# A change to a kernel

A Trainium2 kernel in Tile for eight cores. Each change is traced through the code before it is run; then its result is given, and at the end why.

## The inputs

From the reference program:

~~~python
kernel_name = 'mk_xattn_seq_d1_seqx_r8_bf12a1'
~~~

The reference program's inputs, by name, type and shape, before any split over the cores:

~~~text
x: bfloat16 [32, 128, 128]
ctx_1024: bfloat16 [32, 120, 128]
L0_xattn_sa_wq: bfloat16 [128, 128]
L0_xattn_sa_bq: bfloat16 [128]
L0_xattn_sa_wk: bfloat16 [128, 128]
L0_xattn_sa_bk: bfloat16 [128]
L0_xattn_sa_wv: bfloat16 [128, 128]
L0_xattn_sa_bv: bfloat16 [128]
L0_xattn_sa_wo: bfloat16 [128, 128]
L0_xattn_sa_bo: bfloat16 [128]
L0_xattn_ca_wq: bfloat16 [128, 128]
L0_xattn_ca_bq: bfloat16 [128]
L0_xattn_ca_wk: bfloat16 [128, 128]
L0_xattn_ca_bk: bfloat16 [128]
L0_xattn_ca_wv: bfloat16 [128, 128]
L0_xattn_ca_bv: bfloat16 [128]
L0_xattn_ca_wo: bfloat16 [128, 128]
L0_xattn_ca_bo: bfloat16 [128]
L0_xattn_ln1_g: bfloat16 [128]
L0_xattn_ln1_b: bfloat16 [128]
L0_xattn_ln2_g: bfloat16 [128]
L0_xattn_ln2_b: bfloat16 [128]
L0_xattn_ln3_g: bfloat16 [128]
L0_xattn_ln3_b: bfloat16 [128]
L0_xattn_router_w: bfloat16 [128, 8]
L0_xattn_router_b: bfloat16 [8]
L0_xattn_e_w1: bfloat16 [8, 128, 512]
L0_xattn_e_b1: bfloat16 [8, 512]
L0_xattn_e_w2: bfloat16 [8, 512, 128]
L0_xattn_e_b2: bfloat16 [8, 128]
~~~

## The kernel

This version passes the check below.

~~~python
import numpy as np
import concourse.bass as bass
from concourse import mybir
F32 = mybir.dt.float32
BF = mybir.dt.bfloat16
ACTF = mybir.ActivationFunctionType
ALU = mybir.AluOpType
AX = mybir.AxisListType
B = 4
S = 128
SE = 120
D = 128
H = 16
HD = 8
E = 8
FF = 512
NEG = -30000.0
SCALE = float(1.0 / np.sqrt(8.0))
P0 = "L0_xattn_"
def input_shard_spec():
    ax = ("core_a", "core_b", "hbm")
    return {"x": (ax, None, None), "ctx_1024": (ax, None, None)}
def _consts():
    c = np.zeros((128, 128 + 512 + 4), np.float32)
    c[:, :128] = np.eye(128)
    k = np.arange(128)[:, None]
    q = np.arange(128)[None, :]
    m = np.where(k > q, NEG, 0.0)
    c[:, 128:640] = np.tile(m, (1, 4))
    for j in range(4):
        c[:, 640 + j] = ((np.arange(128) // 8) % 4 == j)
    return c
def kernel(tc, ins, outs):
    nc = tc.nc
    out = outs[0]
    I = {k: v for k, v in ins.items()}
    w = lambda n: I[P0 + n]
    ctab = nc.inline_tensor(_consts(), name="ctab")
    with (
        tc.sbuf_pool(name="const", bufs=1) as cp,
        tc.sbuf_pool(name="work", bufs=2) as wp,
        tc.psum_pool(name="ps", bufs=2) as psS,
        tc.psum_pool(name="pm", bufs=4) as psM,
    ):
        ct = cp.tile([128, 644], F32, name="ct")
        x_sb = cp.tile([128, B, D], BF, name="x_sb")
        c_sb = cp.tile([SE, B, D], BF, name="c_sb")
        nc.sync.dma_start(out=x_sb[:], in_=I["x"].rearrange("b t d -> t b d"))
        nc.scalar.dma_start(out=ct[:], in_=ctab[:])
        W = {}
        def ldw(n, eng):
            W[n] = cp.tile([D, D], BF, name="w_" + n)
            eng.dma_start(out=W[n][:], in_=w(n)[:, :])
        V = {}
        def ldv(n, eng):
            V[n] = cp.tile([D, 1], BF, name="v_" + n)
            eng.dma_start(out=V[n][:], in_=w(n).rearrange("(d o) -> d o", o=1), allow_slow_non_contiguous=True)
        ldw("sa_wq", nc.sync)
        ldw("sa_wk", nc.scalar)
        ldv("sa_bq", nc.gpsimd)
        ldv("sa_bk", nc.gpsimd)
        ldw("sa_wv", nc.sync)
        nc.sync.dma_start(out=c_sb[:], in_=I["ctx_1024"].rearrange("b t d -> t b d"))
        ldw("ca_wk", nc.scalar)
        ldw("ca_wv", nc.sync)
        ldv("ca_bk", nc.gpsimd)
        ldw("sa_wo", nc.sync)
        ldw("ca_wq", nc.sync)
        ldw("ca_wo", nc.sync)
        for n in ("sa_bv", "ca_bq", "ca_bv", "ln1_g", "ln1_b", "ln2_g", "ln2_b"):
            ldv(n, nc.gpsimd)
        rows = {}
        for n in ("sa_bo", "ca_bo", "ln3_g", "ln3_b"):
            rows[n] = cp.tile([1, D], BF, name="r_" + n)
            nc.sync.dma_start(out=rows[n][:], in_=w(n).rearrange("(o d) -> o d", o=1))
        rb = cp.tile([1, E], BF, name="rb")
        nc.sync.dma_start(out=rb[:], in_=w("router_b").rearrange("(o d) -> o d", o=1))
        rw = cp.tile([D, E], BF, name="rw")
        nc.sync.dma_start(out=rw[:], in_=w("router_w")[:, :])
        b1r = cp.tile([32, 128], BF, name="b1r")
        nc.sync.dma_start(out=b1r[:], in_=w("e_b1").rearrange("e (c f) -> (e c) f", f=128))
        b2r = cp.tile([E, D], BF, name="b2r")
        nc.sync.dma_start(out=b2r[:], in_=w("e_b2")[:, :])
        w1 = cp.tile([D, E, FF], BF, name="w1")
        w2 = cp.tile([128, E, 4, D], BF, name="w2")
        for h in range(2):
            es = slice(h * 4, h * 4 + 4)
            nc.sync.dma_start(out=w1[:, es, :], in_=w("e_w1")[es].rearrange("e d f -> d e f"))
            nc.sync.dma_start(out=w2[:, es, :, :], in_=w("e_w2")[es].rearrange("e (c f) d -> f e c d", f=128))
        ident = cp.tile([128, 128], BF, name="ident")
        nc.vector.tensor_copy(ident[:], ct[:, 0:128])
        negm = cp.tile([128, 512], BF, name="negm")
        nc.vector.tensor_copy(negm[:], ct[:, 128:640])
        ones_r = cp.tile([1, 128], BF, name="ones_r")
        nc.vector.memset(ones_r[:], 1.0)
        nhalf = cp.tile([128, B], F32, name="nhalf")
        nc.vector.memset(nhalf[:], -0.5)
        ebase = cp.tile([128, B * E], F32, name="ebase")
        nc.vector.memset(ebase[:], float(np.e))
        b1p = psM.tile([128, 32], BF, name="b1p", tag="m")
        nc.tensor.transpose(b1p[:], b1r[:], ident[0:32, 0:32])
        b1c = cp.tile([128, 32], F32, name="b1c")
        nc.vector.tensor_copy(b1c[:], b1p[:])
        def bcast_row(n):
            ps = psM.tile([128, 128], F32, name="bcp", tag="m")
            nc.tensor.matmul(ps[:], lhsT=ones_r[:], rhs=rows[n][:], start=True, stop=True)
            t = cp.tile([128, 128], F32, name="bc_" + n)
            nc.vector.tensor_copy(t[:], ps[:])
            return t
        g3 = bcast_row("ln3_g")
        b3 = bcast_row("ln3_b")
        def bias_row(pre):
            ps = psM.tile([1, 128], F32, name="brp", tag="m")
            nc.tensor.matmul(ps[:], lhsT=V[pre + "_bv"][:], rhs=W[pre + "_wo"][:], start=True, stop=True)
            t = cp.tile([1, 128], BF, name="br_" + pre)
            nc.vector.tensor_tensor(t[:], ps[:], rows[pre + "_bo"][:], ALU.add)
            return t
        def to_T(src, n, name):
            ps = psM.tile([128, B, n], BF, name="tps", tag="m")
            for b in range(B):
                nc.tensor.transpose(ps[:, b, :], src[:, b, :], ident[0:n, 0:n])
            t = cp.tile([128, B, n], BF, name=name)
            nc.vector.tensor_copy(t[:], ps[:])
            return t
        def proj_T(wt, bias, xT, n, name):
            ps = psM.tile([128, B * n], F32, name="pps", tag="m")
            nc.tensor.matmul(ps[:], lhsT=wt[:], rhs=xT.rearrange("d b n -> d (b n)"), start=True, stop=True)
            t = cp.tile([128, B * n], BF, name=name)
            nc.vector.tensor_scalar(t[:], ps[:], bias[:], None, ALU.add)
            return t
        def mask_q(qT, name):
            t = cp.tile([128, 4, B * S], BF, name=name)
            for j in range(4):
                nc.vector.tensor_scalar(t[:, j, :], qT[:], ct[:, 640 + j : 641 + j], None, ALU.mult)
            return t
        def vproj(srcT, wt, n, name):
            t = cp.tile([n, B, H, 9], BF, name=name)
            nc.gpsimd.memset(t[:], 1.0)
            ps = psM.tile([n, B, D], F32, name="vps", tag="m")
            for b in range(B):
                nc.tensor.matmul(ps[:, b, :], lhsT=srcT[:, b, :], rhs=wt[:], start=True, stop=True)
            for b in range(B):
                nc.vector.tensor_copy(t[:, b, :, 0:8], ps[:, b, :].rearrange("p (h e) -> p h e", e=8))
            return t
        def attn_batch(b, qm, kT, va, n, causal, wo, brow, xT, y_ps):
            PT = wp.tile([n, H, S], BF, name="PT")
            for g2 in range(2):
                ps = psS.tile([n, 2, 4 * S], F32, name="sc", tag="s")
                for gg in range(2):
                    if causal:
                        nc.tensor.matmul(ps[:, gg, :], lhsT=ident[:], rhs=negm[:], start=True, stop=False)
                for gg in range(2):
                    g = g2 * 2 + gg
                    r = slice(32 * g, 32 * g + 32)
                    nc.tensor.matmul(
                        ps[:, gg, :], lhsT=kT[r, b * n : (b + 1) * n], rhs=qm[r, :, b * S : (b + 1) * S],
                        start=not causal, stop=True, tile_position=(32 * g, 0),
                    )
                nc.scalar.activation(
                    PT[:, g2 * 8 : g2 * 8 + 8, :].rearrange("p h q -> p (h q)"),
                    ps.rearrange("p g c -> p (g c)"), ACTF.Exp, scale=SCALE)
            o_ps = psM.tile([128, H, 9], F32, name="o_ps", tag="m")
            for h in range(H):
                nc.tensor.matmul(o_ps[:, h, :], lhsT=PT[:, h, :], rhs=va[:, b, h, :], start=True, stop=True)
            rz = wp.tile([128, H, 1], F32, name="rz")
            nc.vector.reciprocal(rz[:], o_ps[:, :, 8:9])
            o_sb = wp.tile([128, H, HD], BF, name="o_sb")
            nc.vector.tensor_tensor(o_sb[:], o_ps[:, :, 0:8], rz.to_broadcast([128, H, HD]), ALU.mult)
            oT_ps = psM.tile([128, 128], BF, name="oT_ps", tag="m")
            nc.tensor.transpose(oT_ps[:], o_sb.rearrange("p h e -> p (h e)"), ident[:])
            oT = wp.tile([128, 128], BF, name="oT")
            nc.vector.tensor_copy(oT[:], oT_ps[:])
            y_ps = psM.tile([128, D], F32, name="y_ps", tag="m")
            nc.tensor.matmul(y_ps[:], lhsT=xT[:, b, :], rhs=ident[:], start=True, stop=False)
            nc.tensor.matmul(y_ps[:], lhsT=ones_r[:], rhs=brow[:], start=False, stop=False)
            nc.tensor.matmul(y_ps[:], lhsT=oT[:], rhs=wo[:], start=False, stop=True)
            return y_ps
        def stats(y, name):
            st = wp.tile([128, 6], F32, name="st")
            nc.vector.bn_stats(st[:], y)
            mv = wp.tile([128, 2], F32, name="mv")
            nc.vector.bn_aggr(mv[:], st[:])
            ve = wp.tile([128, 1], F32, name="ve")
            nc.gpsimd.tensor_scalar(ve[:], mv[:, 1:2], 1e-5, None, ALU.add)
            rs = wp.tile([128, 1], F32, name="rs")
            nc.gpsimd.tensor_tensor(rs[:], ve[:], nhalf[:, 0:1], ALU.pow)
            return mv, rs
        def ln_T(y_ps, g, bb, dst):
            mv, rs = stats(y_ps[:], "l")
            n_sb = wp.tile([128, D], BF, name="n_sb")
            nc.vector.tensor_scalar(n_sb[:], y_ps[:], mv[:, 0:1], rs[:], ALU.subtract, ALU.mult)
            t_ps = psM.tile([128, 128], BF, name="nT_ps", tag="m")
            nc.tensor.transpose(t_ps[:], n_sb[:], ident[:])
            nc.vector.tensor_scalar(dst, t_ps[:], g[:], bb[:], ALU.mult, ALU.add)
        xT = to_T(x_sb, S, "xT")
        qT = proj_T(W["sa_wq"], V["sa_bq"], xT, S, "qT")
        kT = proj_T(W["sa_wk"], V["sa_bk"], xT, S, "kT")
        qm = mask_q(qT, "qm")
        va = vproj(xT, W["sa_wv"], S, "va")
        brow1 = bias_row("sa")
        x1T = cp.tile([128, B, S], BF, name="x1T")
        for b in range(B):
            y = attn_batch(b, qm, kT, va, S, True, W["sa_wo"], brow1, xT, None)
            ln_T(y, V["ln1_g"], V["ln1_b"], x1T[:, b, :])
        cT = to_T(c_sb, SE, "cT")
        k2T = proj_T(W["ca_wk"], V["ca_bk"], cT, SE, "k2T")
        va2 = vproj(cT, W["ca_wv"], SE, "va2")
        brow2 = bias_row("ca")
        q2T = cp.tile([128, B * S], BF, name="q2T")
        q2m = cp.tile([128, 4, B * S], BF, name="q2m")
        x2T = cp.tile([128, B, S], BF, name="x2T")
        for b in range(B):
            bs = slice(b * S, (b + 1) * S)
            ps = psM.tile([128, S], F32, name="q2ps", tag="m")
            nc.tensor.matmul(ps[:], lhsT=W["ca_wq"][:], rhs=x1T[:, b, :], start=True, stop=True)
            nc.vector.tensor_scalar(q2T[:, bs], ps[:], V["ca_bq"][:], None, ALU.add)
            for j in range(4):
                nc.vector.tensor_scalar(q2m[:, j, bs], q2T[:, bs], ct[:, 640 + j : 641 + j], None, ALU.mult)
            y = attn_batch(b, q2m, k2T, va2, SE, False, W["ca_wo"], brow2, x1T, None)
            ln_T(y, V["ln2_g"], V["ln2_b"], x2T[:, b, :])
        lg_ps = psM.tile([128, B, E], F32, name="lg_ps", tag="m")
        for b in range(B):
            nc.tensor.matmul(lg_ps[:, b, :], lhsT=x2T[:, b, :], rhs=rw[:], start=True, stop=False)
            nc.tensor.matmul(lg_ps[:, b, :], lhsT=ones_r[:], rhs=rb[:], start=False, stop=True)
        lg = wp.tile([128, B, E], F32, name="lg")
        nc.vector.tensor_copy(lg[:], lg_ps[:])
        m8 = wp.tile([128, B, 8], F32, name="m8")
        for b in range(B):
            nc.vector.max(m8[:, b, :], lg[:, b, :])
        sh = wp.tile([128, B, E], F32, name="sh")
        nc.vector.tensor_tensor(sh[:], lg[:], m8[:, :, 0:1].to_broadcast([128, B, E]), ALU.subtract)
        sel = wp.tile([128, B, E], F32, name="sel")
        nc.vector.tensor_tensor(sel[:], lg[:], m8[:, :, 1:2].to_broadcast([128, B, E]), ALU.is_ge)
        ex = wp.tile([128, B, E], F32, name="ex")
        eb = ebase.rearrange("p (b e) -> p b e", e=E)
        nc.gpsimd.tensor_tensor(ex[:], eb, sh[:], ALU.pow)
        zr = wp.tile([128, B, 1], F32, name="zr")
        nc.vector.tensor_reduce(zr[:], ex[:], axis=AX.X, op=ALU.add)
        rzr = wp.tile([128, B, 1], F32, name="rzr")
        nc.vector.reciprocal(rzr[:], zr[:])
        pm = wp.tile([128, B, E], F32, name="pm")
        nc.vector.scalar_tensor_tensor(pm[:], ex[:], -1.0, rzr.to_broadcast([128, B, E]), ALU.add, ALU.mult)
        e2 = wp.tile([128, B, E], F32, name="e2")
        nc.gpsimd.tensor_tensor(e2[:], eb, pm[:], ALU.pow)
        e2s = wp.tile([128, B, E], F32, name="e2s")
        nc.vector.tensor_tensor(e2s[:], e2[:], sel[:], ALU.mult)
        zz = wp.tile([128, B, 1], F32, name="zz")
        nc.vector.tensor_reduce(zz[:], e2s[:], axis=AX.X, op=ALU.add)
        rzz = wp.tile([128, B, 1], F32, name="rzz")
        nc.vector.reciprocal(rzz[:], zz[:])
        cw = wp.tile([128, B, E], F32, name="cw")
        nc.vector.tensor_tensor(cw[:], e2s[:], rzz.to_broadcast([128, B, E]), ALU.mult)
        cwb = wp.tile([128, B, E], BF, name="cwb")
        nc.vector.tensor_copy(cwb[:], cw[:])
        cT_ps = psM.tile([E, B, 128], BF, name="cT_ps", tag="m")
        for b in range(B):
            nc.tensor.transpose(cT_ps[:, b, :], cwb[:, b, :], ident[:])
        cTs = wp.tile([E, B, 128], BF, name="cTs")
        nc.vector.tensor_copy(cTs[:], cT_ps[:])
        acc = cp.tile([128, B, D], F32, name="acc")
        a_ps = psM.tile([128, B, D], F32, name="a_ps", tag="m")
        for b in range(B):
            nc.tensor.matmul(a_ps[:, b, :], lhsT=x2T[:, b, :], rhs=ident[:], start=True, stop=False)
            nc.tensor.matmul(a_ps[:, b, :], lhsT=cTs[:, b, :], rhs=b2r[:], start=False, stop=True)
        nc.vector.tensor_copy(acc[:], a_ps[:])
        for e in range(E):
            hT = wp.tile([128, 4, B * S], BF, name="hT")
            for f2 in range(2):
                h_ps = psS.tile([128, 2, B * S], F32, name="h_ps", tag="s")
                for ff in range(2):
                    f = f2 * 2 + ff
                    nc.tensor.matmul(h_ps[:, ff, :], lhsT=w1[:, e, f * 128 : (f + 1) * 128],
                                     rhs=x2T.rearrange("d b n -> d (b n)"), start=True, stop=True)
                    nc.scalar.activation(hT[:, f, :], h_ps[:, ff, :], ACTF.Gelu, bias=b1c[:, e * 4 + f : e * 4 + f + 1])
            e_ps = psM.tile([128, B, D], F32, name="e_ps", tag="m")
            for b in range(B):
                for f in range(4):
                    nc.tensor.matmul(e_ps[:, b, :], lhsT=hT[:, f, b * S : (b + 1) * S], rhs=w2[:, e, f, :],
                                     start=(f == 0), stop=(f == 3))
            for b in range(B):
                nc.vector.scalar_tensor_tensor(acc[:, b, :], e_ps[:, b, :], cw[:, b, e : e + 1], acc[:, b, :],
                                               ALU.mult, ALU.add)
        mine = cp.tile([128, B * D], BF, name="mine")
        every = cp.tile([128, 8, B * D], BF, name="every")
        for b in range(B):
            mv, rs = stats(acc[:, b, :], "f")
            t = wp.tile([128, D], F32, name="t3")
            nc.vector.scalar_tensor_tensor(t[:], acc[:, b, :], mv[:, 0:1], g3[:], ALU.subtract, ALU.mult)
            nc.vector.scalar_tensor_tensor(mine[:, b * D : (b + 1) * D], t[:], rs[:], b3[:], ALU.mult, ALU.add)
        with tc.collective(replica_groups=[list(range(8))], shared_outs=[every[:]], sems=1) as cc:
            (recv,) = cc.sems
            inc = cc.remote_dma_broadcast_einops(every[:], mine[:], remote_sem=recv, repeat="R p f -> S p R f")
            cc.wait_inc(recv, inc, acquire=[every[:]])
        nc.sync.dma_start(out=out.rearrange("(r b) t d -> t r b d", r=8), in_=every.rearrange("p r (b d) -> p r b d", b=B))
~~~

## The check

Each version is built for the chip and then run in the instruction-level simulator with its race detector on. The run must end, and the outputs must be finite and agree with the reference within bounds. A version can fail by a data race, a semaphore race, a deadlock, NaN or inf, wrong values, a read of memory that it has not written, or a refusal by the build. The simulator fills memory that was never written with NaN and refuses most reads of bytes that still belong to an earlier tile. Tile gives a tile its slot at its first write; tiles of one tag take their slots in the order in which the code first writes them, while other ready work may be reordered; a deadlock over slots is found when the kernel is built. The race detector takes semaphore waits and drains, with what follows from them, as order. Queue order serves between TensorE's matmuls and transposes, except in the row-tile case below; on another engine it does not order a compute instruction's write after an earlier compute instruction's read, whatever the distance. It also counts as data races, when nothing orders them, two engines on one PSUM bank and 32-partition quadrant, reads included; two matmuls from different row tiles of one tiling mode into one bank and quadrant; and two Pool instructions in which different Q7 cores both read or both write the same 16 partitions, the cores being counted from each operand's start partition. A wait on an engine's compute instruction covers its earlier compute instructions. Most reads of SBUF or PSUM bytes last written under another tensor's name are refused, padding included.

## Change 1, to the kernel above

~~~diff
--- before.py
+++ after.py
@@ -1,4 +1,5 @@
 import numpy as np
+import ml_dtypes
 import concourse.bass as bass
 from concourse import mybir
 F32 = mybir.dt.float32
@@ -14,65 +15,65 @@
 HD = 8
 E = 8
 FF = 512
-NEG = -30000.0
 SCALE = float(1.0 / np.sqrt(8.0))
 P0 = "L0_xattn_"
 def input_shard_spec():
     ax = ("core_a", "core_b", "hbm")
     return {"x": (ax, None, None), "ctx_1024": (ax, None, None)}
-def _consts():
-    c = np.zeros((128, 128 + 512 + 4), np.float32)
-    c[:, :128] = np.eye(128)
+def _masks():
+    c = np.zeros((128, 128 + 512), np.float32)
     k = np.arange(128)[:, None]
     q = np.arange(128)[None, :]
-    m = np.where(k > q, NEG, 0.0)
-    c[:, 128:640] = np.tile(m, (1, 4))
+    c[:, 0:128] = k <= q
     for j in range(4):
-        c[:, 640 + j] = ((np.arange(128) // 8) % 4 == j)
-    return c
+        c[:, 128 + 128 * j : 256 + 128 * j] = (((np.arange(128) // 8) % 4) == j)[:, None]
+    return c.astype(ml_dtypes.bfloat16)
 def kernel(tc, ins, outs):
     nc = tc.nc
     out = outs[0]
-    I = {k: v for k, v in ins.items()}
-    w = lambda n: I[P0 + n]
-    ctab = nc.inline_tensor(_consts(), name="ctab")
+    w = lambda n: ins[P0 + n]
+    id_d = nc.inline_tensor(np.eye(128).astype(ml_dtypes.bfloat16), name="id_d")
+    mk_d = nc.inline_tensor(_masks(), name="mk_d")
     with (
         tc.sbuf_pool(name="const", bufs=1) as cp,
-        tc.sbuf_pool(name="work", bufs=2) as wp,
+        tc.sbuf_pool(name="work", bufs=3) as wp,
         tc.psum_pool(name="ps", bufs=2) as psS,
-        tc.psum_pool(name="pm", bufs=4) as psM,
+        tc.psum_pool(name="pm", bufs=1) as psM,
     ):
-        ct = cp.tile([128, 644], F32, name="ct")
-        x_sb = cp.tile([128, B, D], BF, name="x_sb")
-        c_sb = cp.tile([SE, B, D], BF, name="c_sb")
-        nc.sync.dma_start(out=x_sb[:], in_=I["x"].rearrange("b t d -> t b d"))
-        nc.scalar.dma_start(out=ct[:], in_=ctab[:])
-        W = {}
+        W, V, rows = {}, {}, {}
         def ldw(n, eng):
             W[n] = cp.tile([D, D], BF, name="w_" + n)
             eng.dma_start(out=W[n][:], in_=w(n)[:, :])
-        V = {}
         def ldv(n, eng):
             V[n] = cp.tile([D, 1], BF, name="v_" + n)
             eng.dma_start(out=V[n][:], in_=w(n).rearrange("(d o) -> d o", o=1), allow_slow_non_contiguous=True)
+        def ldr(n, eng):
+            rows[n] = cp.tile([1, D], BF, name="r_" + n)
+            eng.dma_start(out=rows[n][:], in_=w(n).rearrange("(o d) -> o d", o=1))
+        x_sb = cp.tile([128, B, D], BF, name="x_sb")
+        c_sb = cp.tile([SE, B, D], BF, name="c_sb")
+        ident = cp.tile([128, 128], BF, name="ident")
+        mk = cp.tile([128, 640], BF, name="mk")
+        xr = ins["x"].rearrange("b t d -> t b d")
+        nc.sync.dma_start(out=x_sb[:, 0:2, :], in_=xr[:, 0:2, :])
+        nc.scalar.dma_start(out=ident[:], in_=id_d[:])
+        ldv("sa_bk", nc.gpsimd)
+        ldv("sa_bq", nc.gpsimd)
+        ldw("sa_wk", nc.scalar)
         ldw("sa_wq", nc.sync)
-        ldw("sa_wk", nc.scalar)
-        ldv("sa_bq", nc.gpsimd)
-        ldv("sa_bk", nc.gpsimd)
+        nc.sync.dma_start(out=x_sb[:, 2:4, :], in_=xr[:, 2:4, :])
+        nc.sync.dma_start(out=mk[:], in_=mk_d[:])
         ldw("sa_wv", nc.sync)
-        nc.sync.dma_start(out=c_sb[:], in_=I["ctx_1024"].rearrange("b t d -> t b d"))
-        ldw("ca_wk", nc.scalar)
+        ldw("sa_wo", nc.sync)
+        for n in ("sa_bv", "ln1_g", "ln1_b", "ca_bk", "ca_bq", "ca_bv", "ln2_g", "ln2_b"):
+            ldv(n, nc.gpsimd)
+        ldr("sa_bo", nc.sync)
+        nc.sync.dma_start(out=c_sb[:], in_=ins["ctx_1024"].rearrange("b t d -> t b d"))
+        ldw("ca_wk", nc.sync)
         ldw("ca_wv", nc.sync)
-        ldv("ca_bk", nc.gpsimd)
-        ldw("sa_wo", nc.sync)
         ldw("ca_wq", nc.sync)
         ldw("ca_wo", nc.sync)
-        for n in ("sa_bv", "ca_bq", "ca_bv", "ln1_g", "ln1_b", "ln2_g", "ln2_b"):
-            ldv(n, nc.gpsimd)
-        rows = {}
-        for n in ("sa_bo", "ca_bo", "ln3_g", "ln3_b"):
-            rows[n] = cp.tile([1, D], BF, name="r_" + n)
-            nc.sync.dma_start(out=rows[n][:], in_=w(n).rearrange("(o d) -> o d", o=1))
+        ldr("ca_bo", nc.sync)
         rb = cp.tile([1, E], BF, name="rb")
         nc.sync.dma_start(out=rb[:], in_=w("router_b").rearrange("(o d) -> o d", o=1))
         rw = cp.tile([D, E], BF, name="rw")
@@ -81,214 +82,272 @@
         nc.sync.dma_start(out=b1r[:], in_=w("e_b1").rearrange("e (c f) -> (e c) f", f=128))
         b2r = cp.tile([E, D], BF, name="b2r")
         nc.sync.dma_start(out=b2r[:], in_=w("e_b2")[:, :])
+        ldr("ln3_g", nc.sync)
+        ldr("ln3_b", nc.sync)
         w1 = cp.tile([D, E, FF], BF, name="w1")
         w2 = cp.tile([128, E, 4, D], BF, name="w2")
         for h in range(2):
             es = slice(h * 4, h * 4 + 4)
             nc.sync.dma_start(out=w1[:, es, :], in_=w("e_w1")[es].rearrange("e d f -> d e f"))
             nc.sync.dma_start(out=w2[:, es, :, :], in_=w("e_w2")[es].rearrange("e (c f) d -> f e c d", f=128))
-        ident = cp.tile([128, 128], BF, name="ident")
-        nc.vector.tensor_copy(ident[:], ct[:, 0:128])
-        negm = cp.tile([128, 512], BF, name="negm")
-        nc.vector.tensor_copy(negm[:], ct[:, 128:640])
+        one1 = cp.tile([1, 1], F32, name="one1")
+        nc.vector.memset(one1[:], 1.0)
+        scr = cp.tile([1, 1], F32, name="scr")
+        nc.scalar.activation(scr[:], one1[:], ACTF.Exp)
         ones_r = cp.tile([1, 128], BF, name="ones_r")
         nc.vector.memset(ones_r[:], 1.0)
         nhalf = cp.tile([128, B], F32, name="nhalf")
         nc.vector.memset(nhalf[:], -0.5)
-        ebase = cp.tile([128, B * E], F32, name="ebase")
-        nc.vector.memset(ebase[:], float(np.e))
-        b1p = psM.tile([128, 32], BF, name="b1p", tag="m")
+        m01 = mk[:, 0:128]
+        hm = mk[:, 128:640].rearrange("p (j q) -> p j q", j=4)
+        va = cp.tile([S, B, H, 9], BF, name="va")
+        nc.gpsimd.memset(va[:], 1.0)
+        va2 = cp.tile([SE, B, H, 9], BF, name="va2")
+        nc.gpsimd.memset(va2[:], 1.0)
+        def bias_row(pre):
+            ps = psM.tile([1, 128], F32, name="brp", tag="q")
+            nc.tensor.matmul(ps[:], lhsT=V[pre + "_bv"][:], rhs=W[pre + "_wo"][:], start=True, stop=True)
+            t = cp.tile([1, 128], BF, name="br_" + pre)
+            nc.vector.tensor_tensor(t[:], ps[:], rows[pre + "_bo"][:], ALU.add)
+            return t
+        def attn(b, qT, km, va, n, causal, wo, brow, xT):
+            PT = wp.tile([n, H, S], BF, name="PT")
+            sc = [psS.tile([n, 2, 4, S], F32, name="sc", tag="s") for _ in range(2)]
+            for j in range(4):
+                for g in range(4):
+                    r = slice(32 * g, 32 * g + 32)
+                    nc.tensor.matmul(sc[g // 2][:, g % 2, j, :], lhsT=km[r, j, b * n : (b + 1) * n], rhs=qT[r, :],
+                                     start=True, stop=True, tile_position=(32 * g, 0))
+            for g2 in range(2):
+                hs = PT[:, g2 * 8 : g2 * 8 + 8, :]
+                nc.scalar.activation(hs.rearrange("p h q -> p (h q)"), sc[g2].rearrange("p g j q -> p (g j q)"),
+                                     ACTF.Exp, scale=SCALE)
+                if causal:
+                    if g2 == 0:
+                        nc.gpsimd.affine_select(out=hs, in_=hs, pattern=[[0, 8], [1, S]], compare_op=ALU.is_ge,
+                                                fill=0.0, base=0, channel_multiplier=-1)
+                    else:
+                        nc.vector.tensor_tensor(hs, hs, m01.unsqueeze(1).to_broadcast([128, 8, S]), ALU.mult)
+            o_ps = psM.tile([128, H, 9], F32, name="o_ps", tag="o")
+            for h in range(H):
+                nc.tensor.matmul(o_ps[:, h, :], lhsT=PT[:, h, :], rhs=va[:, b, h, :], start=True, stop=True)
+            rz = wp.tile([128, H, 1], F32, name="rz")
+            nc.vector.reciprocal(rz[:], o_ps[:, :, 8:9])
+            o_sb = wp.tile([128, H, HD], BF, name="o_sb")
+            nc.vector.tensor_tensor(o_sb[:], o_ps[:, :, 0:8], rz.to_broadcast([128, H, HD]), ALU.mult)
+            oT_ps = psM.tile([128, 128], BF, name="oT_ps", tag="t")
+            nc.tensor.transpose(oT_ps[:], o_sb.rearrange("p h e -> p (h e)"), ident[:])
+            oT = wp.tile([128, 128], BF, name="oT")
+            nc.vector.tensor_copy(oT[:], oT_ps[:])
+            y_ps = psM.tile([128, D], F32, name="y_ps", tag="y")
+            nc.tensor.matmul(y_ps[:], lhsT=xT, rhs=ident[:], start=True, stop=False)
+            nc.tensor.matmul(y_ps[:], lhsT=ones_r[:], rhs=brow[:], start=False, stop=False)
+            nc.tensor.matmul(y_ps[:], lhsT=oT[:], rhs=wo[:], start=False, stop=True)
+            return y_ps
+        def ln_T(y_ps, g, bb, dst):
+            st = wp.tile([128, 6], F32, name="st")
+            nc.vector.bn_stats(st[:], y_ps[:])
+            mv = wp.tile([128, 2], F32, name="mv")
+            nc.vector.bn_aggr(mv[:], st[:])
+            ve = wp.tile([128, 1], F32, name="ve")
+            nc.gpsimd.tensor_scalar(ve[:], mv[:, 1:2], 1e-5, None, ALU.add)
+            rs = wp.tile([128, 1], F32, name="rs")
+            nc.gpsimd.tensor_tensor(rs[:], ve[:], nhalf[:, 0:1], ALU.pow)
+            n_sb = wp.tile([128, D], BF, name="n_sb")
+            nc.vector.tensor_scalar(n_sb[:], y_ps[:], mv[:, 0:1], rs[:], ALU.subtract, ALU.mult)
+            t_ps = psM.tile([128, 128], BF, name="nT_ps", tag="t")
+            nc.tensor.transpose(t_ps[:], n_sb[:], ident[:])
+            nc.vector.tensor_scalar(dst, t_ps[:], g[:], bb[:], ALU.mult, ALU.add)
+        xT = cp.tile([128, B, S], BF, name="xT")
+        kT = cp.tile([128, B, S], BF, name="kT")
+        qT = cp.tile([128, B, S], BF, name="qT")
+        km = cp.tile([128, 4, B * S], BF, name="km")
+        for hf in range(2):
+            bs = slice(2 * hf, 2 * hf + 2)
+            tp = psM.tile([128, 2, S], BF, name="xtp", tag="t")
+            for i in range(2):
+                nc.tensor.transpose(tp[:, i, :], x_sb[:, 2 * hf + i, :], ident[:])
+            nc.scalar.copy(xT[:, bs, :], tp[:])
+            kp = psM.tile([128, 2, S], F32, name="kp", tag="q")
+            nc.tensor.matmul(kp[:], lhsT=W["sa_wk"][:], rhs=xT[:, bs, :], start=True, stop=True)
+            nc.scalar.activation(kT[:, bs, :], kp[:], ACTF.Identity, bias=V["sa_bk"][:])
+            qp = psM.tile([128, 2, S], F32, name="qp", tag="y")
+            nc.tensor.matmul(qp[:], lhsT=W["sa_wq"][:], rhs=xT[:, bs, :], start=True, stop=True)
+            nc.vector.tensor_scalar(qT[:, bs, :], qp[:], V["sa_bq"][:], None, ALU.add)
+            for i in range(2):
+                b = 2 * hf + i
+                nc.vector.tensor_tensor(km[:, :, b * S : (b + 1) * S], kT[:, b, :].unsqueeze(1).to_broadcast([128, 4, S]),
+                                        hm, ALU.mult)
+        vp = psM.tile([S, B, D], F32, name="vp", tag="o")
+        for b in range(B):
+            nc.tensor.matmul(vp[:, b, :], lhsT=xT[:, b, :], rhs=W["sa_wv"][:], start=True, stop=True)
+        for b in range(B):
+            nc.vector.tensor_copy(va[:, b, :, 0:8], vp[:, b, :].rearrange("p (h e) -> p h e", e=8))
+        brow1 = bias_row("sa")
+        x1T = cp.tile([128, B, S], BF, name="x1T")
+        for b in range(2):
+            y = attn(b, qT[:, b, :], km, va, S, True, W["sa_wo"], brow1, xT[:, b, :])
+            ln_T(y, V["ln1_g"], V["ln1_b"], x1T[:, b, :])
+        cT = cp.tile([128, B, SE], BF, name="cT")
+        tp = psM.tile([128, B, SE], BF, name="ctp", tag="q")
+        for b in range(B):
+            nc.tensor.transpose(tp[:, b, :], c_sb[:, b, :], ident[0:SE, 0:SE])
+        nc.vector.tensor_copy(cT[:], tp[:])
+        k2T = cp.tile([128, B * SE], BF, name="k2T")
+        kp = psM.tile([128, B * SE], F32, name="k2p", tag="q")
+        nc.tensor.matmul(kp[:], lhsT=W["ca_wk"][:], rhs=cT.rearrange("d b n -> d (b n)"), start=True, stop=True)
+        nc.vector.tensor_scalar(k2T[:], kp[:], V["ca_bk"][:], None, ALU.add)
+        km2 = cp.tile([128, 4, B * SE], BF, name="km2")
+        for j in range(4):
+            nc.vector.tensor_tensor(km2[:, j, :].rearrange("p (b n) -> p b n", b=B),
+                                    k2T.rearrange("p (b n) -> p b n", b=B),
+                                    hm[:, j : j + 1, 0:SE].to_broadcast([128, B, SE]), ALU.mult)
+        vp = psM.tile([SE, B, D], F32, name="v2p", tag="q")
+        for b in range(B):
+            nc.tensor.matmul(vp[:, b, :], lhsT=cT[:, b, :], rhs=W["ca_wv"][:], start=True, stop=True)
+        nc.vector.tensor_copy(va2[:, :, :, 0:8], vp.rearrange("p b (h e) -> p b h e", e=8))
+        brow2 = bias_row("ca")
+        for b in range(2, 4):
+            y = attn(b, qT[:, b, :], km, va, S, True, W["sa_wo"], brow1, xT[:, b, :])
+            ln_T(y, V["ln1_g"], V["ln1_b"], x1T[:, b, :])
+        x2T = cp.tile([128, B, S], BF, name="x2T")
+        for b in range(B):
+            ps = psM.tile([128, S], F32, name="q2ps", tag="q")
+            nc.tensor.matmul(ps[:], lhsT=W["ca_wq"][:], rhs=x1T[:, b, :], start=True, stop=True)
+            q2T = wp.tile([128, S], BF, name="q2T")
+            nc.vector.tensor_scalar(q2T[:], ps[:], V["ca_bq"][:], None, ALU.add)
+            y = attn(b, q2T, km2, va2, SE, False, W["ca_wo"], brow2, x1T[:, b, :])
+            ln_T(y, V["ln2_g"], V["ln2_b"], x2T[:, b, :])
+        b1p = psM.tile([128, 32], BF, name="b1p", tag="q")
         nc.tensor.transpose(b1p[:], b1r[:], ident[0:32, 0:32])
         b1c = cp.tile([128, 32], F32, name="b1c")
         nc.vector.tensor_copy(b1c[:], b1p[:])
         def bcast_row(n):
-            ps = psM.tile([128, 128], F32, name="bcp", tag="m")
+            ps = psM.tile([128, 128], F32, name="bcp", tag="q")
             nc.tensor.matmul(ps[:], lhsT=ones_r[:], rhs=rows[n][:], start=True, stop=True)
             t = cp.tile([128, 128], F32, name="bc_" + n)
             nc.vector.tensor_copy(t[:], ps[:])
             return t
         g3 = bcast_row("ln3_g")
         b3 = bcast_row("ln3_b")
-        def bias_row(pre):
-            ps = psM.tile([1, 128], F32, name="brp", tag="m")
-            nc.tensor.matmul(ps[:], lhsT=V[pre + "_bv"][:], rhs=W[pre + "_wo"][:], start=True, stop=True)
-            t = cp.tile([1, 128], BF, name="br_" + pre)
-            nc.vector.tensor_tensor(t[:], ps[:], rows[pre + "_bo"][:], ALU.add)
-            return t
-        def to_T(src, n, name):
-            ps = psM.tile([128, B, n], BF, name="tps", tag="m")
-            for b in range(B):
-                nc.tensor.transpose(ps[:, b, :], src[:, b, :], ident[0:n, 0:n])
-            t = cp.tile([128, B, n], BF, name=name)
-            nc.vector.tensor_copy(t[:], ps[:])
-            return t
-        def proj_T(wt, bias, xT, n, name):
-            ps = psM.tile([128, B * n], F32, name="pps", tag="m")
-            nc.tensor.matmul(ps[:], lhsT=wt[:], rhs=xT.rearrange("d b n -> d (b n)"), start=True, stop=True)
-            t = cp.tile([128, B * n], BF, name=name)
-            nc.vector.tensor_scalar(t[:], ps[:], bias[:], None, ALU.add)
-            return t
-        def mask_q(qT, name):
-            t = cp.tile([128, 4, B * S], BF, name=name)
-            for j in range(4):
-                nc.vector.tensor_scalar(t[:, j, :], qT[:], ct[:, 640 + j : 641 + j], None, ALU.mult)
-            return t
-        def vproj(srcT, wt, n, name):
-            t = cp.tile([n, B, H, 9], BF, name=name)
-            nc.gpsimd.memset(t[:], 1.0)
-            ps = psM.tile([n, B, D], F32, name="vps", tag="m")
-            for b in range(B):
-                nc.tensor.matmul(ps[:, b, :], lhsT=srcT[:, b, :], rhs=wt[:], start=True, stop=True)
-            for b in range(B):
-                nc.vector.tensor_copy(t[:, b, :, 0:8], ps[:, b, :].rearrange("p (h e) -> p h e", e=8))
-            return t
-        def attn_batch(b, qm, kT, va, n, causal, wo, brow, xT, y_ps):
-            PT = wp.tile([n, H, S], BF, name="PT")
-            for g2 in range(2):
-                ps = psS.tile([n, 2, 4 * S], F32, name="sc", tag="s")
-                for gg in range(2):
-                    if causal:
-                        nc.tensor.matmul(ps[:, gg, :], lhsT=ident[:], rhs=negm[:], start=True, stop=False)
-                for gg in range(2):
-                    g = g2 * 2 + gg
-                    r = slice(32 * g, 32 * g + 32)
-                    nc.tensor.matmul(
-                        ps[:, gg, :], lhsT=kT[r, b * n : (b + 1) * n], rhs=qm[r, :, b * S : (b + 1) * S],
-                        start=not causal, stop=True, tile_position=(32 * g, 0),
-                    )
-                nc.scalar.activation(
-                    PT[:, g2 * 8 : g2 * 8 + 8, :].rearrange("p h q -> p (h q)"),
-                    ps.rearrange("p g c -> p (g c)"), ACTF.Exp, scale=SCALE)
-            o_ps = psM.tile([128, H, 9], F32, name="o_ps", tag="m")
-            for h in range(H):
-                nc.tensor.matmul(o_ps[:, h, :], lhsT=PT[:, h, :], rhs=va[:, b, h, :], start=True, stop=True)
-            rz = wp.tile([128, H, 1], F32, name="rz")
-            nc.vector.reciprocal(rz[:], o_ps[:, :, 8:9])
-            o_sb = wp.tile([128, H, HD], BF, name="o_sb")
-            nc.vector.tensor_tensor(o_sb[:], o_ps[:, :, 0:8], rz.to_broadcast([128, H, HD]), ALU.mult)
-            oT_ps = psM.tile([128, 128], BF, name="oT_ps", tag="m")
-            nc.tensor.transpose(oT_ps[:], o_sb.rearrange("p h e -> p (h e)"), ident[:])
-            oT = wp.tile([128, 128], BF, name="oT")
-            nc.vector.tensor_copy(oT[:], oT_ps[:])
-            y_ps = psM.tile([128, D], F32, name="y_ps", tag="m")
-            nc.tensor.matmul(y_ps[:], lhsT=xT[:, b, :], rhs=ident[:], start=True, stop=False)
-            nc.tensor.matmul(y_ps[:], lhsT=ones_r[:], rhs=brow[:], start=False, stop=False)
-            nc.tensor.matmul(y_ps[:], lhsT=oT[:], rhs=wo[:], start=False, stop=True)
-            return y_ps
-        def stats(y, name):
-            st = wp.tile([128, 6], F32, name="st")
-            nc.vector.bn_stats(st[:], y)
-            mv = wp.tile([128, 2], F32, name="mv")
-            nc.vector.bn_aggr(mv[:], st[:])
-            ve = wp.tile([128, 1], F32, name="ve")
-            nc.gpsimd.tensor_scalar(ve[:], mv[:, 1:2], 1e-5, None, ALU.add)
-            rs = wp.tile([128, 1], F32, name="rs")
-            nc.gpsimd.tensor_tensor(rs[:], ve[:], nhalf[:, 0:1], ALU.pow)
-            return mv, rs
-        def ln_T(y_ps, g, bb, dst):
-            mv, rs = stats(y_ps[:], "l")
-            n_sb = wp.tile([128, D], BF, name="n_sb")
-            nc.vector.tensor_scalar(n_sb[:], y_ps[:], mv[:, 0:1], rs[:], ALU.subtract, ALU.mult)
-            t_ps = psM.tile([128, 128], BF, name="nT_ps", tag="m")
-            nc.tensor.transpose(t_ps[:], n_sb[:], ident[:])
-            nc.vector.tensor_scalar(dst, t_ps[:], g[:], bb[:], ALU.mult, ALU.add)
-        xT = to_T(x_sb, S, "xT")
-        qT = proj_T(W["sa_wq"], V["sa_bq"], xT, S, "qT")
-        kT = proj_T(W["sa_wk"], V["sa_bk"], xT, S, "kT")
-        qm = mask_q(qT, "qm")
-        va = vproj(xT, W["sa_wv"], S, "va")
-        brow1 = bias_row("sa")
-        x1T = cp.tile([128, B, S], BF, name="x1T")
-        for b in range(B):
-            y = attn_batch(b, qm, kT, va, S, True, W["sa_wo"], brow1, xT, None)
-            ln_T(y, V["ln1_g"], V["ln1_b"], x1T[:, b, :])
-        cT = to_T(c_sb, SE, "cT")
-        k2T = proj_T(W["ca_wk"], V["ca_bk"], cT, SE, "k2T")
-        va2 = vproj(cT, W["ca_wv"], SE, "va2")
-        brow2 = bias_row("ca")
-        q2T = cp.tile([128, B * S], BF, name="q2T")
-        q2m = cp.tile([128, 4, B * S], BF, name="q2m")
-        x2T = cp.tile([128, B, S], BF, name="x2T")
-        for b in range(B):
-            bs = slice(b * S, (b + 1) * S)
-            ps = psM.tile([128, S], F32, name="q2ps", tag="m")
-            nc.tensor.matmul(ps[:], lhsT=W["ca_wq"][:], rhs=x1T[:, b, :], start=True, stop=True)
-            nc.vector.tensor_scalar(q2T[:, bs], ps[:], V["ca_bq"][:], None, ALU.add)
-            for j in range(4):
-                nc.vector.tensor_scalar(q2m[:, j, bs], q2T[:, bs], ct[:, 640 + j : 641 + j], None, ALU.mult)
-            y = attn_batch(b, q2m, k2T, va2, SE, False, W["ca_wo"], brow2, x1T, None)
-            ln_T(y, V["ln2_g"], V["ln2_b"], x2T[:, b, :])
-        lg_ps = psM.tile([128, B, E], F32, name="lg_ps", tag="m")
-        for b in range(B):
-            nc.tensor.matmul(lg_ps[:, b, :], lhsT=x2T[:, b, :], rhs=rw[:], start=True, stop=False)
-            nc.tensor.matmul(lg_ps[:, b, :], lhsT=ones_r[:], rhs=rb[:], start=False, stop=True)
-        lg = wp.tile([128, B, E], F32, name="lg")
-        nc.vector.tensor_copy(lg[:], lg_ps[:])
-        m8 = wp.tile([128, B, 8], F32, name="m8")
-        for b in range(B):
-            nc.vector.max(m8[:, b, :], lg[:, b, :])
-        sh = wp.tile([128, B, E], F32, name="sh")
-        nc.vector.tensor_tensor(sh[:], lg[:], m8[:, :, 0:1].to_broadcast([128, B, E]), ALU.subtract)
-        sel = wp.tile([128, B, E], F32, name="sel")
-        nc.vector.tensor_tensor(sel[:], lg[:], m8[:, :, 1:2].to_broadcast([128, B, E]), ALU.is_ge)
-        ex = wp.tile([128, B, E], F32, name="ex")
-        eb = ebase.rearrange("p (b e) -> p b e", e=E)
-        nc.gpsimd.tensor_tensor(ex[:], eb, sh[:], ALU.pow)
-        zr = wp.tile([128, B, 1], F32, name="zr")
-        nc.vector.tensor_reduce(zr[:], ex[:], axis=AX.X, op=ALU.add)
-        rzr = wp.tile([128, B, 1], F32, name="rzr")
-        nc.vector.reciprocal(rzr[:], zr[:])
-        pm = wp.tile([128, B, E], F32, name="pm")
-        nc.vector.scalar_tensor_tensor(pm[:], ex[:], -1.0, rzr.to_broadcast([128, B, E]), ALU.add, ALU.mult)
-        e2 = wp.tile([128, B, E], F32, name="e2")
-        nc.gpsimd.tensor_tensor(e2[:], eb, pm[:], ALU.pow)
-        e2s = wp.tile([128, B, E], F32, name="e2s")
-        nc.vector.tensor_tensor(e2s[:], e2[:], sel[:], ALU.mult)
-        zz = wp.tile([128, B, 1], F32, name="zz")
-        nc.vector.tensor_reduce(zz[:], e2s[:], axis=AX.X, op=ALU.add)
-        rzz = wp.tile([128, B, 1], F32, name="rzz")
-        nc.vector.reciprocal(rzz[:], zz[:])
-        cw = wp.tile([128, B, E], F32, name="cw")
-        nc.vector.tensor_tensor(cw[:], e2s[:], rzz.to_broadcast([128, B, E]), ALU.mult)
-        cwb = wp.tile([128, B, E], BF, name="cwb")
-        nc.vector.tensor_copy(cwb[:], cw[:])
-        cT_ps = psM.tile([E, B, 128], BF, name="cT_ps", tag="m")
-        for b in range(B):
-            nc.tensor.transpose(cT_ps[:, b, :], cwb[:, b, :], ident[:])
-        cTs = wp.tile([E, B, 128], BF, name="cTs")
-        nc.vector.tensor_copy(cTs[:], cT_ps[:])
+        x2f = x2T.rearrange("d b (n) -> d (b n)")
+        def tk(src, i):
+            return src[:, (i // 2) * 256 + (i % 2) : (i // 2) * 256 + 256 : 2]
         acc = cp.tile([128, B, D], F32, name="acc")
-        a_ps = psM.tile([128, B, D], F32, name="a_ps", tag="m")
-        for b in range(B):
-            nc.tensor.matmul(a_ps[:, b, :], lhsT=x2T[:, b, :], rhs=ident[:], start=True, stop=False)
-            nc.tensor.matmul(a_ps[:, b, :], lhsT=cTs[:, b, :], rhs=b2r[:], start=False, stop=True)
-        nc.vector.tensor_copy(acc[:], a_ps[:])
-        for e in range(E):
-            hT = wp.tile([128, 4, B * S], BF, name="hT")
-            for f2 in range(2):
-                h_ps = psS.tile([128, 2, B * S], F32, name="h_ps", tag="s")
-                for ff in range(2):
-                    f = f2 * 2 + ff
+        cw = cp.tile([128, B, E], F32, name="cw")
+        def router(hf):
+            s0 = 2 * hf
+            lg_ps = psM.tile([128, 2, E], F32, name="lg_ps", tag="q")
+            for i in range(2):
+                nc.tensor.matmul(lg_ps[:, i, :], lhsT=tk(x2f, s0 + i), rhs=rw[:], start=True, stop=False)
+                nc.tensor.matmul(lg_ps[:, i, :], lhsT=ones_r[:], rhs=rb[:], start=False, stop=True)
+            lg = wp.tile([128, 2, E], F32, name="lg")
+            nc.vector.tensor_copy(lg[:], lg_ps[:])
+            m8 = wp.tile([128, 2, 8], F32, name="m8")
+            for i in range(2):
+                nc.vector.max(m8[:, i, :], lg[:, i, :])
+            bc = [128, 2, E]
+            sh = wp.tile(bc, F32, name="sh")
+            nc.vector.tensor_tensor(sh[:], lg[:], m8[:, :, 0:1].to_broadcast(bc), ALU.subtract)
+            sel = wp.tile(bc, F32, name="sel")
+            nc.vector.tensor_tensor(sel[:], lg[:], m8[:, :, 1:2].to_broadcast(bc), ALU.is_ge)
+            th = wp.tile(bc, F32, name="th")
+            nc.scalar.activation(th[:], sh[:], ACTF.Tanh, scale=0.5)
+            den = wp.tile(bc, F32, name="den")
+            nc.vector.tensor_scalar(den[:], th[:], -1.0, 1.0, ALU.mult, ALU.add)
+            rden = wp.tile(bc, F32, name="rden")
+            nc.vector.reciprocal(rden[:], den[:])
+            ex = wp.tile(bc, F32, name="ex")
+            nc.vector.scalar_tensor_tensor(ex[:], th[:], 1.0, rden[:], ALU.add, ALU.mult)
+            zr = wp.tile([128, 2, 1], F32, name="zr")
+            nc.vector.tensor_reduce(zr[:], ex[:], axis=AX.X, op=ALU.add)
+            rzr = wp.tile([128, 2, 1], F32, name="rzr")
+            nc.vector.reciprocal(rzr[:], zr[:])
+            pm = wp.tile(bc, F32, name="pm")
+            nc.vector.scalar_tensor_tensor(pm[:], ex[:], -1.0, rzr.to_broadcast(bc), ALU.add, ALU.mult)
+            t2 = wp.tile(bc, F32, name="t2")
+            nc.scalar.activation(t2[:], pm[:], ACTF.Tanh, scale=0.5)
+            den2 = wp.tile(bc, F32, name="den2")
+            nc.vector.tensor_scalar(den2[:], t2[:], -1.0, 1.0, ALU.mult, ALU.add)
+            rden2 = wp.tile(bc, F32, name="rden2")
+            nc.vector.reciprocal(rden2[:], den2[:])
+            e2 = wp.tile(bc, F32, name="e2")
+            nc.vector.scalar_tensor_tensor(e2[:], t2[:], 1.0, rden2[:], ALU.add, ALU.mult)
+            e2s = wp.tile(bc, F32, name="e2s")
+            nc.vector.tensor_tensor(e2s[:], e2[:], sel[:], ALU.mult)
+            zz = wp.tile([128, 2, 1], F32, name="zz")
+            nc.vector.tensor_reduce(zz[:], e2s[:], axis=AX.X, op=ALU.add)
+            rzz = wp.tile([128, 2, 1], F32, name="rzz")
+            nc.vector.reciprocal(rzz[:], zz[:])
+            nc.vector.tensor_tensor(cw[:, s0 : s0 + 2, :], e2s[:], rzz.to_broadcast(bc), ALU.mult)
+            cwb = wp.tile(bc, BF, name="cwb")
+            nc.vector.tensor_copy(cwb[:], cw[:, s0 : s0 + 2, :])
+            cT_ps = psM.tile([E, 2, 128], BF, name="cT_ps", tag="q")
+            for i in range(2):
+                nc.tensor.transpose(cT_ps[:, i, :], cwb[:, i, :], ident[:])
+            cTs = wp.tile([E, 2, 128], BF, name="cTs")
+            nc.vector.tensor_copy(cTs[:], cT_ps[:])
+            a_ps = psM.tile([128, 2, D], F32, name="a_ps", tag="t")
+            for i in range(2):
+                nc.tensor.matmul(a_ps[:, i, :], lhsT=tk(x2f, s0 + i), rhs=ident[:], start=True, stop=False)
+                nc.tensor.matmul(a_ps[:, i, :], lhsT=cTs[:, i, :], rhs=b2r[:], start=False, stop=True)
+            nc.vector.tensor_copy(acc[:, s0 : s0 + 2, :], a_ps[:])
+        mine = cp.tile([128, B, D], BF, name="mine")
+        cnt = [0]
+        def item(e, s0, ns):
+            nt = ns * 128
+            hT = wp.tile([128, 4, nt], BF, name="hT")
+            fpt = 1024 // nt
+            for f2 in range(4 // fpt):
+                h_ps = psS.tile([128, fpt, nt], F32, name="h_ps", tag="s")
+                for ff in range(fpt):
+                    f = f2 * fpt + ff
                     nc.tensor.matmul(h_ps[:, ff, :], lhsT=w1[:, e, f * 128 : (f + 1) * 128],
-                                     rhs=x2T.rearrange("d b n -> d (b n)"), start=True, stop=True)
+                                     rhs=x2f[:, s0 * 128 : s0 * 128 + nt], start=True, stop=True)
                     nc.scalar.activation(hT[:, f, :], h_ps[:, ff, :], ACTF.Gelu, bias=b1c[:, e * 4 + f : e * 4 + f + 1])
-            e_ps = psM.tile([128, B, D], F32, name="e_ps", tag="m")
-            for b in range(B):
+            e_ps = psM.tile([128, ns, D], F32, name="e_ps", tag="oy"[cnt[0] % 2])
+            cnt[0] += 1
+            for i in range(ns):
                 for f in range(4):
-                    nc.tensor.matmul(e_ps[:, b, :], lhsT=hT[:, f, b * S : (b + 1) * S], rhs=w2[:, e, f, :],
+                    nc.tensor.matmul(e_ps[:, i, :], lhsT=tk(hT[:, f, :], i), rhs=w2[:, e, f, :],
                                      start=(f == 0), stop=(f == 3))
-            for b in range(B):
-                nc.vector.scalar_tensor_tensor(acc[:, b, :], e_ps[:, b, :], cw[:, b, e : e + 1], acc[:, b, :],
-                                               ALU.mult, ALU.add)
-        mine = cp.tile([128, B * D], BF, name="mine")
-        every = cp.tile([128, 8, B * D], BF, name="every")
-        for b in range(B):
-            mv, rs = stats(acc[:, b, :], "f")
-            t = wp.tile([128, D], F32, name="t3")
-            nc.vector.scalar_tensor_tensor(t[:], acc[:, b, :], mv[:, 0:1], g3[:], ALU.subtract, ALU.mult)
-            nc.vector.scalar_tensor_tensor(mine[:, b * D : (b + 1) * D], t[:], rs[:], b3[:], ALU.mult, ALU.add)
-        with tc.collective(replica_groups=[list(range(8))], shared_outs=[every[:]], sems=1) as cc:
-            (recv,) = cc.sems
-            inc = cc.remote_dma_broadcast_einops(every[:], mine[:], remote_sem=recv, repeat="R p f -> S p R f")
-            cc.wait_inc(recv, inc, acquire=[every[:]])
-        nc.sync.dma_start(out=out.rearrange("(r b) t d -> t r b d", r=8), in_=every.rearrange("p r (b d) -> p r b d", b=B))
+            for i in range(ns):
+                a = acc[:, s0 + i, :]
+                nc.vector.scalar_tensor_tensor(a, e_ps[:, i, :], cw[:, s0 + i, e : e + 1], a, ALU.mult, ALU.add)
+        def ln3(hf):
+            s0 = 2 * hf
+            mv = wp.tile([128, 2, 2], F32, name="mv3")
+            for i in range(2):
+                st = wp.tile([128, 6], F32, name="st3")
+                nc.vector.bn_stats(st[:], acc[:, s0 + i, :])
+                nc.vector.bn_aggr(mv[:, i, :], st[:])
+            ve = wp.tile([128, 2, 1], F32, name="ve3")
+            nc.gpsimd.tensor_scalar(ve[:], mv[:, :, 1:2], 1e-5, None, ALU.add)
+            rs = wp.tile([128, 2, 1], F32, name="rs3")
+            nc.gpsimd.tensor_tensor(rs[:], ve[:], nhalf[:, 0:2].unsqueeze(2), ALU.pow)
+            for i in range(2):
+                t = wp.tile([128, D], F32, name="t3")
+                nc.vector.scalar_tensor_tensor(t[:], acc[:, s0 + i, :], mv[:, i, 0:1], g3[:], ALU.subtract, ALU.mult)
+                nc.vector.scalar_tensor_tensor(mine[:, s0 + i, :], t[:], rs[:, i, :], b3[:], ALU.mult, ALU.add)
+        every = [cp.tile([128, 8, 2 * D], BF, name="every%d" % h) for h in range(2)]
+        def send(hf):
+            m = mine[:, 2 * hf : 2 * hf + 2, :].rearrange("p i d -> p (i d)")
+            with tc.collective(replica_groups=[list(range(8))], shared_outs=[every[hf][:]], sems=1) as cc:
+                (recv,) = cc.sems
+                inc = cc.remote_dma_broadcast_einops(every[hf][:], m, remote_sem=recv, repeat="R p f -> S p R f")
+                cc.wait_inc(recv, inc, acquire=[every[hf][:]])
+            o = out.rearrange("(r c b) (q i) d -> c b q r (i d)", r=8, c=2, b=2, i=2)
+            for b in range(2):
+                nc.sync.dma_start(out=o[hf, b], in_=every[hf][b * 64 : b * 64 + 64])
+        router(0)
+        item(0, 0, 2)
+        item(1, 0, 2)
+        router(1)
+        for e in range(2, 8):
+            item(e, 0, 4)
+        ln3(0)
+        send(0)
+        item(0, 2, 2)
+        item(1, 2, 2)
+        ln3(1)
+        send(1)
~~~

### Trace

1. Hunks in order.
- Constants: `_consts` becomes `_masks` ([128, 640], bf16), and the identity gets its own inline tensor.
- Pools: `work` goes to 3 bufs. `pm` goes to 1 buf with tags q, o, t, y.
- Loads: reordered, `x` in two halves, `ldr` helper, `ident` and `mk` by DMA.
- Attention: K is masked instead of Q, the causal mask comes after Exp, and scores loop j outside g.
- The self-attention K and Q projections run in halves. Cross-attention preparation sits between self-attention batches 1 and 2.
- Tail: tokens are taken with step 2 (`tk`). Router, experts 0 and 1, final norm and collective are split in two. `pow` in the router becomes Tanh.

2. Masks. `c[:, 0:128] = k <= q` is [128, 128]. Columns 128 to 639 hold four blocks, block j being 1 where `(p // 8) % 4 == j`. `mk` is [128, 640] bf16, so its DMA needs no cast; `ident` likewise. `m01` and `hm` are views of `mk`, written whole by one DMA.

3. Does PSUM fit? `sc` is [n, 2, 4, 128] F32, 4096 B, two banks; two slots make four. Tag q's largest are `v2p` at 4·128·4 = 2048 B and `k2p` at 480·4 = 1920 B. Tag o holds `vp` and `e_ps` at 2048 B. Tag t holds `a_ps` at 1024 B. Tag y holds `qp` at 1024 B and `e_ps` at 2048 B. That is 4 + 4 = 8 banks, exactly the eight that exist.

4. Do different row tiles meet in one bank? The write is `sc[g // 2][:, g % 2, j, :]`, with j occupying 512 B. g=0 takes the first tile's bank 0, g=1 its bank 1, g=2 and g=3 the second tile's banks 0 and 1. Each bank is written only by row group g, at j = 0, 1, 2, 3 on columns 0, 128, 256, 384. The Trainium skill on PSUM says two row tiles in one bank and quadrant collide; here row group and bank correspond one to one. A later `sc` in the same slot follows the Exp that read the earlier one.

5. Does `start=True` per j spoil a sum? Each is a complete single matmul. Clearing the bank's bits keeps the data of earlier columns, so nothing is lost.

6. Head order. PT index `g2*8 + (g%2)*4 + j` equals 4g + j. Rows 32g to 32g+31 masked by block j leave dims 8(4g+j) to 8(4g+j)+7, which is head 4g+j. Masking K instead of Q gives the same product. `km[r, j, b*n:(b+1)*n]` has n=128; `km2` is [128, 4, 480] with n=120, and b=3 ends at 480.

7. Causal selection. `affine_select` evaluates 0·h + 1·q − p ≥ 0 on `hs`, keeping k ≤ q, for heads 0 to 7. Heads 8 to 15 are multiplied by `m01` broadcast over 8 heads. Both agree with the old mask. Operands are SBUF, legal for Pool. Exp is now unmasked, so could inf·0 arise? Scores carry scale 0.354 and unmasked ones were already exponentiated without a maximum; upper-triangle scores come from the same kind of dot product, so finite values are expected. Each instruction works in place with equal element positions.

8. Activation with a bf16 bias: `bias=V["sa_bk"][:]`. The old kernel gave ACT an F32 bias only, so this is a new form. The Trainium skill on activation tables says per-partition SBUF pointers and bf16 or fp32 operands work; it does not forbid this dtype. Some doubt remains about a builder check.

9. Halves of projection. At hf=0, `xtp` (t) receives two transposes, ScalarE copies, `kp` (q) and `qp` (y) are produced, and `km` is filled for b=0 and 1. At hf=1 the same slots wait for their readers, all of which come earlier in the code. `km` regions for b=0..3 are all written before their reading batch. `va` is set to 1 before columns 0:8 are overwritten, so column 8 stays one; `va2` likewise on 120 partitions.

10. Can one-slot tags deadlock? In attn the order is o, t, y, then t again in `ln_T`. `oT_ps` is read by the `oT` copy before `nT_ps` needs t. `y_ps` is read by `bn_stats` and the `n_sb` op, neither needing another y. Between batches 1 and 2 tag q carries `ctp`, `k2p`, `v2p`, `brp` in turn, each evacuated at once. In `router`, `lg_ps` is copied before `cT_ps` takes q; `a_ps` holds t while it needs only `cTs`, whose copy depends on q. `item` alternates o and y through `cnt`. No cycle appears.

11. Interleaved groups. `a_ps` i=0 starts with an x2T product and ends with `cTs`. If i=1's start were moved between them, the first sum would be lost. Both write one bank of one tensor, so their written order on TensorE holds; nothing calls for that swap.

12. `h_ps` with nt=256: fpt = 4, [128, 4, 256], so ff=0 and 1 share a bank. Gelu of ff=0 reads while the ff=1 matmul could write. Both access one tensor, and same-bank pairs of two engines within a tensor are serialised by the generated dependencies. With nt=512, fpt = 2 and each ff has a bank. Both forms are 4096 B; `hT` slots take the larger size.

13. Token permutation. `tk(x2f, i)` gives 0:256:2, 1:256:2, 256:512:2, 257:512:2, 128 columns each. Row p of slot 2c+i is flat token 256c + 2p + i, hence batch 2c + p//64 and t = 2(p%64) + i. The output view `(r c b) (q i) d -> c b q r (i d)` with partitions b·64 to b·64+63 is exactly that. `item(0, 2, 2)` reads x2f columns 256:512 and indexes `hT` locally with 0 and 1 while `acc` and `cw` use 2+i. Consistent.

14. Expert coverage: half 0 gets experts 0, 1, then 2..7. Half 1 gets 2..7, then 0, 1. `router(1)` initialises `acc[:, 2:4]` before `item(2, 0, 4)`. `ln3(0)` follows the last half-0 item.

15. Router algebra: (1+tanh(x/2))/(1−tanh(x/2)) = e^x. Here `sh` ≤ 0 and `pm` lies in [−1, 0], so the denominator lies in [1, 2]. No division by zero; cancellation near tanh = −1 costs about 1e-7 absolute.

16. Collectives. `send(0)` broadcasts `mine[:, 0:2]` into `every0`; later writes touch `mine[:, 2:4]`. `send(1)` uses `every1`. Each has its own `recv`, `inc` and wait. Could a fast peer's second increment meet the first wait? The two contexts ask for separate `sems=1` and separate outputs; the printed lines show no shared semaphore, and how numbers are recycled is not printed. All cores issue in the same order.

17. Space: `w1`, `w2` 8 KiB each, `every` 8 KiB, `hT` and `PT` 12 KiB each, masks and the rest small; far below the limit.

18. Weighing: no fault is established. The riskiest new accesses are the row-tiled score writes, closed by `sc[g // 2][:, g % 2, j, :]`, and the second collective, closed by its own `every[hf]` and `recv`. Residual doubts are the bf16 bias and semaphore recycling. The forecast is a pass.

Verdict before the run: it passes the check (chance of passing: 77 in 100).

### Result

The version passed the check.

## Why change 1 passed

A near version read memory that it had not written, or went out of bounds:

~~~text
concourse.bass_interp.WorkerFailure: Worker process crashed during simulation: 1 (exit code 1), 2 (exit code 1), 3 (exit code 1), 4 (exit code 1), 5 (exit code 1), 6 (exit code 1), 7 (exit code 1), 8 (exit code 1)
Worker 1 raised RuntimeError: Attempt to read data for sbuf tensor acc_794 (id: 134) accessed memory that's uninitialized
(The other workers' errors are in this exception's `raised`, and on stderr.)
~~~

From that version to this one:

~~~diff
--- before.py
+++ after.py
@@ -200,8 +200,7 @@
         km2 = cp.tile([128, 4, B * SE], BF, name="km2")
         for j in range(4):
-            nc.vector.tensor_scalar(km2[:, j, :], k2T[:], hmf[:, j : j + 1], None, ALU.mult) if False else \
-                nc.vector.tensor_tensor(km2[:, j, :].rearrange("p (b n) -> p b n", b=B),
-                                        k2T.rearrange("p (b n) -> p b n", b=B),
-                                        hm[:, j : j + 1, 0:SE].to_broadcast([128, B, SE]), ALU.mult)
+            nc.vector.tensor_tensor(km2[:, j, :].rearrange("p (b n) -> p b n", b=B),
+                                    k2T.rearrange("p (b n) -> p b n", b=B),
+                                    hm[:, j : j + 1, 0:SE].to_broadcast([128, B, SE]), ALU.mult)
         vp = psM.tile([SE, B, D], F32, name="v2p", tag="q")
         for b in range(B):
@@ -341,7 +340,6 @@
             for b in range(2):
                 nc.sync.dma_start(out=o[hf, b], in_=every[hf][b * 64 : b * 64 + 64])
-        items = [(0, 0, 2), (1, 0, 2)] + [(e, 0, 4) for e in range(2, 8)] + [(0, 2, 2), (1, 2, 2)]
+        router(0)
         item(0, 0, 2)
-        router(0)
         item(1, 0, 2)
         router(1)
~~~

The riskiest place is the first use of `acc`, a running sum that each `item` reads and writes through `nc.vector.scalar_tensor_tensor(a, e_ps[:, i, :], cw[:, s0 + i, e : e + 1], a, ALU.mult, ALU.add)`. Nothing clears `acc` at creation. Its first value comes from `nc.vector.tensor_copy(acc[:, s0 : s0 + 2, :], a_ps[:])`, inside `router`, which also writes `cw`.

This version calls `router(0)` before `item(0, 0, 2)`, so `acc[:, 0:2, :]` and `cw[:, 0:2, :]` are written first. `router(1)` precedes the loop's `item(2, 0, 4)`, the first item to touch slots 2 and 3. `item(0, 2, 2)` and `item(1, 2, 2)` come later still.

The near version has `item(0, 0, 2)` ahead of `router(0)`. A read traced before any write has no producer to wait on, so the simulator stopped with `sbuf tensor acc_794` "uninitialized". The message names the tensor, not the reading instruction; but only `item` and the later `ln3` read `acc`, and only `item(0, 0, 2)` stood ahead of the `router` call that writes its slots, so the read is that accumulation. `cw` was equally unwritten there.

The other differing lines only drop a dead `if False` branch and the unused `items` list. The deciding rule, no read of unwritten memory, comes from the stated check and the message; the order comes from the code. In the earlier kernel `nc.vector.tensor_copy(acc[:], a_ps[:])` preceded the expert loop.

On a chip. No chip run of this version is shown, and a pass in the simulator leaves that open.

The trace in hindsight. No step by itself decided it. Step 14 comes nearest: it closes the second half with "`router(1)` initialises `acc[:, 2:4]` before `item(2, 0, 4)`", but never says that `router(0)` writes `acc[:, 0:2]` and `cw` before `item(0, 0, 2)`, the order on which the near version failed.

Step 10 is inexact in "it needs only `cTs`": the `a_ps` matmuls also read `x2f`, `ident` and `b2r`, all written earlier, so the absence of a cycle stands.

Step 7's finite scores rest on expectation. The pass settles, for the check, the doubts over the bf16 bias in step 8 and the semaphores in step 16.

To carry over. When a change splits an accumulator's initialisation into parts and reorders them among the accumulating calls, check for each part that its first write stands before its first read-modify-write, along with any weights written beside it.
